# A change to a kernel

A Trainium2 kernel in raw Bass. Each change is traced through the code before it is run; then its result is given, and at the end why.

## The inputs

The reference program's inputs, by name, type and shape:

~~~text
L0_attn_x: float32 [2, 2048, 512]
L0_attn_q_w: float32 [512, 512]
L0_attn_k_w: float32 [32, 512]
L0_attn_v_w: float32 [32, 512]
L0_attn_o_w: float32 [512, 512]
L0_ffn_router_logits: float32 [512, 8]
L0_ffn_gating_einsum: float32 [8, 2, 512, 512]
L0_ffn_linear: float32 [8, 512, 512]
L0_ffn_per_expert_scale: float32 [8]
L0_ffn_router_scale: float32 [512]
L1_attn_W_in: float32 [512, 1536]
L1_attn_b_in: float32 [1536]
L1_attn_W_out: float32 [512, 512]
L1_attn_b_out: float32 [512]
L1_attn_gamma: float32 [512]
L1_attn_beta: float32 [512]
L1_ffn_gate_w: float32 [1408, 512]
L1_ffn_up_w: float32 [1408, 512]
L1_ffn_down_w: float32 [512, 1408]
L1_ffn_gate_s: float32 [1408]
L1_ffn_up_s: float32 [1408]
L1_ffn_down_s: float32 [512]
~~~

## The kernel

This version passes the check below. Parts that the changes do not touch are left out, as marked.

~~~python
from contextlib import ExitStack
import concourse.bass as bass
from concourse import mybir
F32 = mybir.dt.float32
F32R = mybir.dt.float32r
I32 = mybir.dt.int32
U32 = mybir.dt.uint32
ALU = mybir.AluOpType
ACT = mybir.ActivationFunctionType
AX = mybir.AxisListType
P = 128
B, S, D = 2, 2048, 512
T = B * S
NT = T // P
DC = D // P
E, H = 8, 512
# ... lines 17 to 20 left out
HEADS, HD = 16, 32
INTER = 1408
IC = INTER // P
# ... lines 24 to 28 left out
class Memory:
# ... lines 30 to 33 left out
    def sb(self, name, shape, dt=F32):
        return self.ctx.enter_context(self.nc.sbuf_tensor(f"{self.stage}_{name}", shape, dt))
    def ps(self, name, shape, dt=F32):
        return self.ctx.enter_context(self.nc.psum_tensor(f"{self.stage}_{name}_ps", shape, dt))
    def sem(self, name):
        handle = self.nc.alloc_semaphore(f"{self.stage}_{name}_sem")
        self.sems_held.append(handle)
# ... lines 41 to 64 left out
def setup_stage(nc, const):
    with ExitStack() as ctx:
        mem = Memory(nc, ctx, "setup")
        filled, picked = mem.sem("filled"), mem.sem("picked")
        block = ctx.enter_context(nc.Block())
        @block.gpsimd
        def _(pool):
            pool.memset(const["ident"][:], 0.0).then_inc(filled, 1)
            pool.memset(const["before"][:], 1.0).then_inc(filled, 1)
            pool.memset(const["ones"][:], 1.0).then_inc(filled, 1)
# ... lines 75 to 81 left out
def routing_stage(nc, stage, const, x, scale, logits_w, expert_scale, w_experts, box, yn, plan):
    with ExitStack() as ctx:
        mem = Memory(nc, ctx, stage)
# ... lines 85 to 106 left out
        both = lgT[:, (4 + 2 * TOPK) * W:(5 + 2 * TOPK) * W, :].rearrange("p w (e t) -> p (w e) t", t=NT)
# ... lines 108 to 132 left out
        whi_rdy, neg_rdy, wlo_in, next_in = mem.sem("whi_rdy"), mem.sem("neg_rdy"), mem.sems("wlo_in", 2), mem.sem("next_in")
# ... lines 134 to 140 left out
        block = ctx.enter_context(nc.Block())
        def piece(buf, n):
            return buf[:, n * WPIECE:(n + 1) * WPIECE]
        @block.sync
        def _(sp):
            def load(t, k):
                sp.dma_start(xb[:, k, :], x[bass.ds(t * P, P), :]).then_inc(x_in[k], 16)
            for t in range(NX):
                load(t, t)
                sp.sem_inc(y_st[t], 16)
            sp.dma_start(wl[:], logits_w).then_inc(w_in, 16)
            sp.dma_start(rs[:], scale).then_inc(w_in, 16)
# ... lines 153 to 159 left out
            for n in range(2 * WPIECES):
                arrived = raw_in[n] if n < WPIECES else next_in
                sp.dma_start(piece(box["lo"], n).bitcast(F32), w_experts[n // WPIECES, :, n % WPIECES, :]).then_inc(arrived, 16)
# ... lines 163 to 166 left out
        def _(pool):
# ... lines 168 to 193 left out
            for n in range(WPIECES):
                pool.wait_ge(neg_rdy, n + 1)
                pool.dma_start(piece(box["lo"], n).bitcast(F32), box["raw"][:, n % 2, :], accum_op=ALU.add).then_inc(wlo_in[n % 2], 16)
# ... lines 197 to 199 left out
        def _(act):
# ... lines 201 to 203 left out
            def step(t, k, i, last):
# ... lines 205 to 207 left out
                act.activation(yT[:, k % 2, :], tr[:, k % 2, :], ACT.Copy).then_inc(yT_rdy, 1)
                if not (isinstance(t, int) and t == 0):
                    keep(t - 1, (k - 1) % 2)
            def keep(t, k):
                act.wait_ge(lgT_rdy, t + 1)
                act.activation(lgT[0:E, bass.ds(t, 1), :], lgT_ps[k].unsqueeze(1), ACT.Copy).then_inc(lgT_kept, 1)
# ... lines 214 to 219 left out
            act.activation(small["egap"][:], small["gap"][:], ACT.Exp).then_inc(egap_rdy, 1)
            for n in range(WPIECES):
                act.wait_ge(raw_in[n], 16)
                act.activation(piece(box["hi"], n), piece(box["lo"], n).bitcast(F32), ACT.Copy).then_inc(whi_rdy, 1)
# ... lines 224 to 226 left out
                act.activation(box["raw"][:, n % 2, :], piece(box["hi"], n).bitcast(F32), ACT.Copy, scale=-1.0).then_inc(neg_rdy, 1)
        @block.tensor
        def _(pe):
            pe.sem_inc(yT_rdy, 4)
            pe.sem_inc(lgT_kept, 2)
            pe.wait_ge(wr_rdy, DC)
            def turn(t, k):
                pe.wait_ge(y_rdy, t + 1)
                pe.wait_ge(yT_rdy, t + 3)
                for c in range(DC):
                    ins = pe.transpose(tr[:, k % 2, c * P:(c + 1) * P], yb[:, k % NX, c * P:(c + 1) * P], const["ident"][:])
                ins.then_inc(tr_rdy, 1)
# ... lines 239 to 277 left out
        def _(dve):
# ... lines 279 to 298 left out
            def step(t, k, i, last):
# ... lines 300 to 305 left out
                dve.reciprocal(rstd[:, bass.ds(t, 1)], sd[:, bass.ds(t, 1)]).then_inc(rstd_rdy, 1)
# ... lines 307 to 355 left out
            dve.tensor_copy(plan["slot"][:].rearrange("p k t -> p (k t)"), slotf[:])
# ... lines 357 to 393 left out
def expert_stage(nc, stage, const, yn, ys, w_experts, box, plan):
    with ExitStack() as ctx:
        mem = Memory(nc, ctx, stage)
        w_hi, w_lo, raw = box["hi"], box["lo"], box["raw"]
        AHEAD = 4
# ... lines 399 to 409 left out
        at = mem.ps("at", [P, 2, H])
# ... lines 411 to 416 left out
        block = ctx.enter_context(nc.Block())
# ... lines 418 to 420 left out
        def _(pool):
# ... lines 422 to 433 left out
            def refill(j, e):
                with pool.If(e > 0):
# ... lines 436 to 439 left out
                    for n in range(WPIECES):
                        pool.wait_ge(raw_in[n % 2], read * (16 * WPIECES // 2) + 16 * (n // 2 + 1))
                        part = bass.ds(off + n * WPIECE, WPIECE)
                        pool.tensor_tensor(w_hi[:, part], raw[:, n % 2, :], const["ones"][:, 0:1].to_broadcast([P, WPIECE]), ALU.mult).then_inc(hi_w, 1)
# ... lines 444 to 450 left out
            pool.sem_inc(w_rdy, WPIECES)
# ... lines 452 to 455 left out
            for n in range(WPIECES):
                part = slice((WPIECES + n) * WPIECE, (WPIECES + n + 1) * WPIECE)
                raw_part = w_lo[:, part].bitcast(F32)
                pool.tensor_tensor(w_hi[:, part], raw_part, const["ones"][:, 0:1].to_broadcast([P, WPIECE]), ALU.mult).then_inc(hi_next, 1)
# ... lines 460 to 471 left out
        def _(sp):
            sp.sem_inc(st[0], 16)
            sp.sem_inc(st[1], 16)
# ... lines 475 to 481 left out
        def _(pe):
            warm(pe, const, tr[:, 0, 0:P], 10)
            used = pe.value_load(plan["used"][0:1, 0:1], min_val=FULL, max_val=NTL)
            def where_used(j, matmuls, done):
                if isinstance(j, int) and j >= FULL:
                    with pe.If(used > j):
                        matmuls()
                    with pe.Else():
                        pe.sem_inc(done, 1)
# ... lines 491 to 531 left out
            pe.sem_inc(xlo_rdy, 2)
            pe.sem_inc(alo_rdy, 2)
            pe.sem_inc(ac_rdy, 1)
            pe.sem_inc(dn_rdy, 2)
# ... lines 536 to 556 left out
        def _(act):
            def x_part(j, k):
                act.wait_ge(tr_rdy, j + 1)
                act.activation(x_hi[:, k, :], tr[:, k, :], ACT.Copy).then_inc(xhi_rdy, 1)
# ... lines 561 to 563 left out
            def a_part(j, k):
                act.wait_ge(at_rdy, j + 1)
                act.activation(a_hi[:, k, :], at[:, k, :], ACT.Copy).then_inc(ahi_rdy, 1)
            def out(j, k, i):
                act.wait_ge(dn_rdy, j + 3)
                act.wait_ge(st[k], 16 * (i + 1))
                act.activation(ob[:, k, :], dn[:, k, :], ACT.Copy).then_inc(ob_rdy, 1)
# ... lines 571 to 587 left out
        def _(dve):
# ... lines 589 to 594 left out
            def a_part(j, k):
                dve.wait_ge(ahi_rdy, j + 1)
                dve.tensor_tensor(a_lo[:, k, :], at[:, k, :], a_hi[:, k, :].bitcast(F32), ALU.subtract).then_inc(alo_rdy, 1)
# ... lines 598 to 610 left out
class Front:
    def __init__(self, mem, const, x, nx, ny, joined=None, x_new=None, ng=2):
        self.const, self.x, self.nx, self.ny, self.joined, self.x_to, self.ng = const, x, nx, ny, joined, x_new, ng
# ... lines 614 to 643 left out
    def gather(self, pool, begin=0, end=NT):
        ys, plan = self.joined
        for t in range(begin, end):
            if t >= self.ng:
                pool.wait_ge(self.x_rdy, t - self.ng + 1)
            for k in range(TOPK):
                pool.indirect_dma_start(
                    self.gb[:, t % self.ng, k, :], None, ys, bass.IndirectOffsetOnAxis(ap=plan["slot"][:, k, t:t + 1], axis=0),
# ... lines 652 to 670 left out
    def normalise(self, dve, t, k, i, ky, ahead):
# ... lines 672 to 678 left out
        dve.reciprocal(self.rstd[:, k % 2:k % 2 + 1], self.sd[:, k % 2:k % 2 + 1]).then_inc(self.rstd_rdy, 1)
# ... lines 680 to 687 left out
    def free(self, pe):
        pe.sem_inc(self.lo_rdy, 2)
    def turn(self, pe, t, k, ky):
        pe.wait_ge(self.y_rdy, t + 1)
        pe.wait_ge(self.lo_rdy, t + 1)
        for c in range(DC):
            ins = pe.transpose(self.tr[:, k % 2, c * P:(c + 1) * P], self.yb[:, ky, c * P:(c + 1) * P], self.const["ident"][:])
        ins.then_inc(self.tr_rdy, 1)
    def hi(self, act, t, k, to):
        act.wait_ge(self.tr_rdy, t + 1)
        act.activation(to, self.tr[:, k % 2, :].rearrange("p (c m) -> p c m", c=DC), ACT.Copy).then_inc(self.hi_rdy, 1)
# ... lines 699 to 706 left out
def projection_stage(nc, stage, const, x, x_new, joined, q_w, k_w, v_w, q_parts, kst, v, spare):
    with ExitStack() as ctx:
        mem = Memory(nc, ctx, stage)
        ys, plan = joined
        NQ = HEADS * HD
        NG, QC = NT // GA, NQ // P
        NX, NGB, NY, NQB = 8, 6, 2, 4
        AHEAD = GA
# ... lines 715 to 723 left out
        wkv_hi, wkv_lo = mem.sb("wkv_hi", [P, DC, 4 * HD], F32R), mem.sb("wkv_lo", [P, DC, 4 * HD], F32R)
        q_hi, q_lo = mem.sb("q_hi", [P, NQB, QW], F32R), mem.sb("q_lo", [P, NQB, QW], F32R)
        vT = mem.sb("vT", [HD, QW])
        tr = mem.ps("tr", [P, 2, D])
        q_ps = mem.ps("q", [P, 2, QW])
        kv_ps = mem.ps("kv", [P, QW])
        v_ps = mem.ps("v", [P, GA, HD])
# ... lines 731 to 735 left out
        block = ctx.enter_context(nc.Block())
# ... lines 737 to 739 left out
        def _(sp):
            def load(t):
                sp.dma_start(xb[:, t % NX, :], x[bass.ds(t * P, P), :]).then_inc(x_in[t % NX], 16)
            def keep(t):
                sp.wait_ge(sm["x_rdy"], t + 1)
                sp.dma_start(x_new[bass.ds(t * P, P), :], xb[:, t % NX, :]).then_inc(x_st[t % NX], 16)
# ... lines 746 to 749 left out
            def query(s):
                g, m, k = s // QC, s % QC, s % NQB
                sp.wait_ge(sm["qlo_rdy"], s + 1)
                for n, part in enumerate((q_hi, q_lo)):
# ... lines 754 to 756 left out
            for n in range(3):
                sp.dma_start(raw_kv[:, :, n * HD:(n + 1) * HD], k_w).then_inc(sm["kv_in"], 16)
            sp.dma_start(raw_kv[:, :, 3 * HD:], v_w).then_inc(sm["kv_in"], 16)
# ... lines 760 to 765 left out
            for t in range(AHEAD + 3):
                keep(t)
            for s in range(NT):
                if s + AHEAD + 3 < NT:
                    keep(s + AHEAD + 3)
# ... lines 771 to 781 left out
        def _(pool):
            def gather(t):
                if t >= NGB:
                    pool.wait_ge(sm["x_rdy"], t - NGB + 1)
                for k in range(TOPK):
                    pool.indirect_dma_start(
                        gb[:, t % NGB, k, :], None, ys, bass.IndirectOffsetOnAxis(ap=plan["slot"][:, k, t:t + 1], axis=0),
# ... lines 789 to 791 left out
            pool.memset(kst[96:98, :].bitcast(F32), 1.0).then_inc(sm["ones_rdy"], 1)
# ... lines 793 to 796 left out
        def _(pe):
            def turn(t):
                pe.wait_ge(sm["y_rdy"], t + 1)
                if t >= 2:
                    pe.wait_ge(sm["lo_rdy"], t - 1)
                for c in range(DC):
                    ins = pe.transpose(tr[:, t % 2, c * P:(c + 1) * P], yb[:, t % NY, c * P:(c + 1) * P], const["ident"][:])
                ins.then_inc(sm["tr_rdy"], 1)
            def keys_values(g):
# ... lines 806 to 812 left out
                for c in range(DC):
                    for n, (a, b) in enumerate(products((wkv_hi[:, c, :], wkv_lo[:, c, :]), (y_hi[:, g2, c, :], y_lo[:, g2, c, :]))):
                        ins = pe.matmul(kv_ps[:], a, b, start=(c == 0 and n == 0), stop=(c == DC - 1 and n == 2))
                ins.then_inc(sm["kv_rdy"], 1)
            def query(s):
# ... lines 818 to 820 left out
                for c in range(DC):
# ... lines 822 to 824 left out
                    for n, (a, b) in enumerate(products(wq, (y_hi[:, g2, c, :], y_lo[:, g2, c, :]))):
                        ins = pe.matmul(q_ps[:, s % 2, :], a, b, start=(c == 0 and n == 0), stop=(c == DC - 1 and n == 2))
                ins.then_inc(sm["q_rdy"], 1)
            def values(g):
# ... lines 829 to 831 left out
                for j in range(GA):
                    ins = pe.transpose(v_ps[:, j, :], vT[:, j * P:(j + 1) * P], const["ident"][0:HD, 0:HD])
                ins.then_inc(sm["v_rdy"], 1)
            for t in range(AHEAD):
                turn(t)
            keys_values(0)
            for s in range(NT):
                if s + AHEAD < NT:
                    turn(s + AHEAD)
# ... lines 841 to 846 left out
        def _(act):
# ... lines 848 to 852 left out
            def normalise(t):
# ... lines 854 to 856 left out
                act.activation(yb[:, t % NY, :], xb[:, t % NX, :], ACT.Identity, bias=shift[:, t % 2:t % 2 + 1], scale=rs[:, t % 2:t % 2 + 1]).then_inc(sm["y_rdy"], 1)
            def high(t):
# ... lines 859 to 861 left out
                act.activation(tile_of(y_hi, t), tr[:, t % 2, :].rearrange("p (c m) -> p c m", c=DC), ACT.Copy).then_inc(sm["hi_rdy"], 1)
            def weights_kv():
                act.wait_ge(sm["kv_in"], 64)
                act.activation(wkv_hi[:], raw_kv, ACT.Copy).then_inc(sm["kvhi_rdy"], 1)
            def weights_q(c):
                act.wait_ge(w_in[c], 16)
                act.activation(wq_hi[:, c, :], raw_q[:, c, :], ACT.Copy).then_inc(sm["qwhi_rdy"], 1)
            def keys_values(g):
                act.wait_ge(sm["kv_rdy"], g + 1)
                act.activation(kst[0:3 * HD, g * QW:(g + 1) * QW], kv_ps[0:3 * HD, :], ACT.Copy).then_inc(sm["khi_rdy"], 1)
                if g:
                    act.wait_ge(sm["v_rdy"], g)
                act.activation(vT[:], kv_ps[3 * HD:, :], ACT.Copy).then_inc(sm["vT_rdy"], 1)
            def values(g):
                act.wait_ge(sm["v_rdy"], g + 1)
                act.activation(v[:, g * GA:(g + 1) * GA, :], v_ps[:], ACT.Copy).then_inc(sm["v_kept"], 1)
            def query(s):
# ... lines 879 to 882 left out
                act.activation(q_hi[:, k, :], q_ps[:, s % 2, :], ACT.Copy).then_inc(sm["qhi_rdy"], 1)
# ... lines 884 to 919 left out
        def _(dve):
# ... lines 921 to 932 left out
            def scales(t):
# ... lines 934 to 937 left out
                dve.reciprocal(rs[:, k:k + 1], sd[:, k:k + 1]).then_inc(sm["rs_rdy"], 1)
# ... lines 939 to 949 left out
            def keys(g):
                dve.wait_ge(sm["khi_rdy"], g + 1)
                kl = kst[HD:2 * HD, g * QW:(g + 1) * QW]
                dve.tensor_tensor(kl, kv_ps[HD:2 * HD, :], kl.bitcast(F32), ALU.subtract).then_inc(sm["klo_rdy"], 1)
# ... lines 954 to 969 left out
            scales(3)
            weights_q(0)
            low(1)
            weights_q(1)
            low(2)
            weights_q(2)
            low(3)
            weights_q(3)
            front(4)
            front(5)
            scales(4)
            front(6)
            scales(5)
            for s in range(NT):
                if s + AHEAD + 3 < NT:
                    front(s + AHEAD + 3)
                if s + AHEAD + 2 < NT:
                    scales(s + AHEAD + 2)
                if s + AHEAD < NT:
                    low(s + AHEAD)
                if s % QC == 1:
                    keys(s // QC)
                if s:
                    query(s - 1)
            query(NT - 1)
QT = S // P
# ... lines 996 to 1002 stand in the diff
HPAIRS = PAIRS // 2
QUADS = (1, 3, 5)
LAG_QUAD = 3
# ... lines 1006 to 1012 stand in the diff
        mem = Memory(nc, ctx, stage)
        qst = mem.sb("qst", [P, 2, HEADS, P], F32R)
        pt = mem.sb("pt", [P, RING, HALF * P])
        pairs = mem.sb("pairs", [P, HPAIRS, HALF * P])
        mx = mem.sb("mx", [P, HEADS, KBLOCKS])
        neg = mem.sb("neg", [P, HALF])
        msplit = mem.sb("msplit", [P, 2, HALF], F32R)
# ... lines 1020 to 1035 stand in the diff
        BATCHES = N * UNITS // BATCH
        PIECES_ALL = 2 * N * UNITS
# ... lines 1038 to 1043 stand in the diff
                for lag in (LAG_QUAD, LAG_SUM):
                    half, j = divmod(p - lag, HPAIRS)
                    if 0 <= half < HALVES and (j in QUADS if lag == LAG_QUAD else j > QUADS[-1]):
                        due.append((half, j))
            return due
        def sums_until(half, j):
            return half * SUMS + (QUADS.index(j | 1) + 1 if j <= QUADS[-1] else len(QUADS) + j - QUADS[-1])
        @block.sync
        def _(sp):
            def load(x):
                n, h = divmod(x, 2)
                k = n % 2
                for r, part in enumerate((0, 0, 1)):
                    src = q_parts[part, h * HALF * HD:(h + 1) * HALF * HD, n * P:(n + 1) * P].rearrange("(h d) q -> d h q", d=HD)
                    sp.dma_start(qst[r * HD:(r + 1) * HD, k, h * HALF:(h + 1) * HALF, :].bitcast(F32), src).then_inc(q_in[k][h], 16)
            def maxima(x):
                n, h = divmod(x, 2)
                sp.wait_ge(mT_kept, x + 1)
                for part in range(2):
                    row = KROWS + part
                    sp.dma_start(qst[row:row + 1, n % 2, h * HALF:(h + 1) * HALF, :].bitcast(F32),
                                 mT[part * HALF:(part + 1) * HALF, :]).then_inc(m_in[h], 16)
            for x in range(4):
                load(x)
            for c in range(DC):
                sp.dma_start(raw[:, c, :], o_w[:, c, :]).then_inc(w_in, 16)
            maxima(0)
            for x in range(HALVES):
                if x + 1 < HALVES:
                    maxima(x + 1)
                if x + 4 < HALVES:
                    sp.wait_ge(s_rdy, HPIECES * (x + 1))
# ... lines 1076 to 1084 stand in the diff
                kt, g = divmod(r, 2)
                if r == 0:
                    pe.wait_ge(m_in[h], n * 32 + 32)
# ... lines 1088 to 1094 stand in the diff
                n, h = divmod(half, 2)
# ... lines 1096 to 1124 stand in the diff
                else:
# ... lines 1126 to 1157 stand in the diff
            act.sem_inc(pair_rdy, RING // 2)
# ... lines 1159 to 1164 stand in the diff
                if g == 0:
# ... lines 1166 to 1172 stand in the diff
                pool.wait_ge(whi_rdy, c + 1)
                pool.tensor_tensor(w_lo[:, c, :], raw[:, c, :], w_hi[:, c, :].bitcast(F32), ALU.subtract)
            for p in range(N * PAIRS):
# ... lines 1176 to 1182 stand in the diff
                    pool.dma_start(pairs[:, j - 1, :], pairs[:, j, :], accum_op=ALU.add).then_inc(quad_in[QUADS.index(j)], 16)
        @block.vector
        def _(dve):
            dve.sem_inc(mT_rdy, 1)
            def maxi(a):
                half, r = divmod(a, HPIECES)
# ... lines 1189 to 1198 stand in the diff
                dve.wait_ge(neg_rdy, 2 * half + 2)
                dve.tensor_tensor(msplit[:, 1, :], neg[:], msplit[:, 0, :].bitcast(F32), ALU.subtract).then_inc(ms_rdy, 1)
            def keep(half):
                n, h = divmod(half, 2)
# ... lines 1203 to 1249 stand in the diff
        NX = 4
        a_hi = mem.sb("a_hi", [P, 2, D], F32R)
        a_lo = mem.sb("a_lo", [P, 2, D], F32R)
        xb = mem.sb("xb", [P, NX, D])
        ob = mem.sb("ob", [P, 2, D])
        pr = mem.ps("pr", [P, 2, D])
        x_in, st = mem.sems("x_in", NX), mem.sems("st", 2)
        hi_rdy, lo_rdy, pr_rdy, ob_rdy = (mem.sem(n) for n in ("hi_rdy", "lo_rdy", "pr_rdy", "ob_rdy"))
        block = ctx.enter_context(nc.Block())
        def rows(t):
            return attn[:, bass.ds(t, 1)].rearrange("p a h m -> p a (h m)")
        @block.sync
        def _(sp):
            def load(t, k):
                sp.dma_start(xb[:, k, :], x[bass.ds(t * P, P), :]).then_inc(x_in[k], 16)
            for k in range(2):
                sp.sem_inc(st[k], 16)
            for t in range(NX):
                load(t, t)
            def step(t, k, i, last):
                sp.wait_ge(ob_rdy, t + 3)
                sp.dma_start(x_new[bass.ds(t * P, P), :], ob[:, k % 2, :]).then_inc(st[k % 2], 16)
                if not last:
                    load(t + NX, k)
            looped(sp, NT, NX, step)
            for k in range(2):
                sp.wait_ge(st[k], 16 * (NT // 2 + 1))
        @block.scalar
        def _(act):
            act.sem_inc(pr_rdy, 2)
            def step(t, k, i, last):
                act.wait_ge(pr_rdy, t + 1)
                act.activation(a_hi[:, k % 2, :].unsqueeze(1), rows(t), ACT.Copy).then_inc(hi_rdy, 1)
# ... lines 1283 to 1298 left out
        def _(pe):
            pe.sem_inc(ob_rdy, 2)
            def step(t, k, i, last):
                pe.wait_ge(lo_rdy, t + 1)
                pe.wait_ge(ob_rdy, t + 1)
                for c in range(DC):
                    cut = slice(c * P, (c + 1) * P)
                    for n, (a, b) in enumerate(products((a_hi[:, k % 2, cut], a_lo[:, k % 2, cut]), (w_hi[:, c, :], w_lo[:, c, :]))):
# ... lines 1307 to 1311 left out
def ffn_stage(nc, stage, const, x, x_new, joined, w_gate, w_up, w_down, gate_s, up_s, down_s, x_out):
    with ExitStack() as ctx:
        mem = Memory(nc, ctx, stage)
# ... lines 1315 to 1322 left out
        HALVES = -(-IC // 2)
        rb, ob = mem.sb("rb", [P, GF, D]), mem.sb("ob", [P, GF, D])
        gs, us, ds_ = mem.sb("gs", [P, IC]), mem.sb("us", [P, IC]), mem.sb("ds", [P, D])
        diff, total, flag = mem.sb("diff", [P, 3 * HALVES]), mem.sb("total", [P, 1]), mem.sb("flag", [1, 1], I32)
        gu = mem.ps("gu", [P, 2, 2, FW])
        dn = mem.ps("dn", [P, GF, D])
# ... lines 1329 to 1333 left out
        gu_rdy, sg_rdy, h_rdy, hhi_rdy, hlo_rdy, dn_rdy, o_half, o_rdy = (
            mem.sem(n) for n in ("gu_rdy", "sg_rdy", "h_rdy", "hhi_rdy", "hlo_rdy", "dn_rdy", "o_half", "o_rdy"))
        block = ctx.enter_context(nc.Block())
        NG = NT // GF
        res = x_new if joined else x
        AHEAD = 3
# ... lines 1340 to 1354 left out
        def _(sp):
# ... lines 1356 to 1376 left out
            for g in range(NG):
                for j in range(GF):
                    sp.wait_ge(o_rdy, g * GF + (j + 1))
# ... lines 1380 to 1384 left out
                for j in range(GF):
                    sp.wait_ge(o_rdy, g * GF + (j + 3))
# ... lines 1387 to 1409 left out
        def _(pe):
            f.free(pe)
            pe.sem_inc(h_rdy, 2)
            pe.sem_inc(o_rdy, 2)
            pe.sem_inc(hlo_rdy, 2)
            def turn(g):
                for j in range(GF):
                    f.turn(pe, g * GF + j, j, j)
            def passes(a, b, low):
                return [(x, y) for x, y, is_low in zip(*zip(*products(a, b)), (False, True, False)) if low or not is_low]
            def up(g, g2, m, low):
                k = (g2 * IC + m) % 2
                pe.wait_ge(h_rdy, g * IC + (m + 1))
                for q, (hi, lo) in enumerate(((wg_hi, wg_lo), (wu_hi, wu_lo))):
                    for c in range(DC):
                        ab = passes((y_hi[:, g2, c, :], y_lo[:, g2, c, :]), (hi[:, m, c * P:(c + 1) * P], lo[:, m, c * P:(c + 1) * P]), low)
                        for n, (y, w) in enumerate(ab):
                            ins = pe.matmul(gu[:, k, q, :], w, y, start=(c == 0 and n == 0), stop=(c == DC - 1 and n == len(ab) - 1))
                ins.then_inc(gu_rdy, 1)
            def compare():
                pe.wait_ge(diff_rdy, 2)
                pe.wait_ge(h_rdy, IC + 1)
                pe.matmul(gu[0:1, 1, 0, 0:1], const["ones"][:, 0:1], total[:], start=True, stop=True).then_inc(diff_rdy, 1)
            def down(g, j, low, first=False):
                pe.wait_ge(o_rdy, g * GF + (j + 1))
                for m in range(IC):
# ... lines 1436 to 1443 left out
                    for n, (a, b) in enumerate(ab):
                        ins = pe.matmul(dn[:, j, :], a, b, start=(m == 0 and n == 0), stop=(m == IC - 1 and n == len(ab) - 1))
                ins.then_inc(dn_rdy, 1)
            def step(g, g2, low):
# ... lines 1448 to 1450 left out
                if exists(g + 1):
                    turn(g + 1)
# ... lines 1453 to 1455 left out
            turn(0)
# ... lines 1457 to 1461 left out
            turn(1)
# ... lines 1463 to 1474 left out
        def _(act):
# ... lines 1476 to 1478 left out
            def high(m):
                act.wait_ge(gu_in[m], 32)
                act.activation(wu_hi[:, m, :], raw_u[:, m, :], ACT.Copy).then_inc(whi_u, 1)
# ... lines 1482 to 1491 left out
            def gate(g, m):
                k = (g * IC + m) % 2
                act.wait_ge(gu_rdy, g * IC + (m + 1))
                act.activation(sg[:, k, :], gu[:, k, 0, :], ACT.Silu, scale=gs[:, m:m + 1]).then_inc(sg_rdy, 1)
            def part(g, m):
                act.wait_ge(h_rdy, g * IC + (m + 3))
                act.activation(h_hi[:, m, :], hf[:, (g * IC + m) % 2, :], ACT.Copy).then_inc(hhi_rdy, 1)
# ... lines 1499 to 1525 left out
            for q in range(HALVES):
                if q == HALVES - 2:
# ... lines 1528 to 1545 left out
        def _(dve):
# ... lines 1547 to 1567 left out
            def output(g, j):
                dve.wait_ge(dn_rdy, g * GF + (j + 1))
                if g:
                    dve.wait_ge(st[j], 16 * g)
                dve.tensor_tensor(ob[:, j, :], dn[:, j, :], ds_[:], ALU.mult).then_inc(o_half, 1)
                dve.wait_ge(o_half, g * GF + (j + 1))
                dve.wait_ge(r_in[j], 16 * (g + 1))
                dve.tensor_tensor(ob[:, j, :], ob[:, j, :], rb[:, j, :], ALU.add).then_inc(o_rdy, 1)
# ... lines 1576 to 1618 left out
            dve.wait_ge(cmp_rdy, 3 * HALVES)
            dve.tensor_reduce(total[:], diff[:], AX.X, ALU.add).then_inc(diff_rdy, 1)
# ... lines 1621 to 1641 left out
def keyvalue_stage(nc, stage, const, x, w_kv, w_qT, w_out, b_kv, b_q, b_out, gamma, beta, beta_row, angles, x_out):
    with ExitStack() as ctx:
        mem = Memory(nc, ctx, stage)
# ... lines 1645 to 1672 left out
        asum, half, afac = mem.sb("asum", [P, DC]), mem.sb("half", [P, 1]), mem.sb("afac", [P, DC])
# ... lines 1674 to 1684 left out
        block = ctx.enter_context(nc.Block())
        SUMS_AT, PARTS_AT = NB, NB + 2
        LATE_PARTS = 2
        LEAD = 3
        @block.sync
        def _(sp):
# ... lines 1691 to 1704 left out
            for t in range(NT):
                if t + LEAD + 2 < NT:
                    sp.wait_ge(sm["y2_rdy"], t + LEAD + 1)
# ... lines 1708 to 1735 left out
        def _(pe):
            def turn(t):
                k = t % 2
                pe.wait_ge(sm["y2_rdy"], t + 1)
                if t >= 2:
                    pe.wait_ge(sm["yT_rdy"], t - 1)
                    pe.wait_ge(sm["tlo_rdy"], t - 1)
                for c in range(DC):
                    ins = pe.transpose(tr[:, k, c * P:(c + 1) * P], y2[:, k, c * P:(c + 1) * P], const["ident"][:])
                ins.then_inc(sm["tr_rdy"], 1)
# ... lines 1746 to 1770 left out
            def sums(b):
                pe.wait_ge(sm["acc_rdy"], (b + 1) * NB)
                if b:
                    pe.wait_ge(sm["a_kept"], b)
                for c in range(DC):
                    ins = pe.matmul(a_ps[:, c:c + 1], acc[:, b, c * P:(c + 1) * P], const["ones"][:, 0:1], start=True, stop=True)
                ins.then_inc(sm["a_rdy"], 1)
# ... lines 1778 to 1793 left out
            def out(t):
# ... lines 1795 to 1807 left out
                ins.then_inc(sm["o_rdy"], 1)
# ... lines 1809 to 1856 left out
        def _(act):
            def roots(t):
# ... lines 1859 to 1863 left out
                act.activation(sd[:, k, 1:2], mv[:, k, 1:2], ACT.Sqrt, bias=eps2[:], scale=1.0 + LN_EPS).then_inc(sm["sd_rdy"], 1)
            def normalise(t):
# ... lines 1866 to 1869 left out
                act.activation(y2[:, k, :], xb[:, k, :], ACT.Identity, bias=shift_x[:, t, 1:2], scale=rs[:, k, 1:2]).then_inc(sm["y2_rdy"], 1)
            def high(t):
# ... lines 1872 to 1875 left out
                act.activation(t_hi[:, k, :], tr[:, k, :], ACT.Copy).then_inc(sm["thi_rdy"], 1)
            def keep(t):
                act.activation(yT[:, t, :], tr[:, t % 2, :], ACT.Copy).then_inc(sm["yT_rdy"], 1)
            def weight(c):
                act.wait_ge(w_in[c], 16)
                act.activation(wk_hi[:, c, :], raw[:, 2 * c:2 * c + 2, :].rearrange("p h d -> p (h d)"), ACT.Copy, scale=gam[:, c:c + 1]).then_inc(sm["whi_rdy"], 1)
# ... lines 1882 to 1890 left out
            def mixed(b, m):
                act.wait_ge(sm["m_rdy"], b * DC + m + 1)
                act.activation(m_hi[b][:, m, :], m_ps[:], ACT.Copy, scale=gam[:, m:m + 1]).then_inc(sm["mhi_rdy"], 1)
            def high_again(t):
                if t < 2:
                    act.wait_ge(sm["kv_rdy"], NT - 1 + t)
                else:
                    act.wait_ge(sm["o_rdy"], t - 1)
                act.activation(t_hi[:, t % 2, :], yT[:, t, :], ACT.Copy).then_inc(sm["ohi_rdy"], 1)
# ... lines 1900 to 1929 left out
            def whole(t):
                act.wait_ge(xs_in[t % NX], 16 * (t // NX + 1))
                act.wait_ge(sm["scale_rdy"], t + 1)
                act.activation(xb[:, t % NX, :], xb[:, t % NX, :], ACT.Identity, bias=shift_x[:, t, 0:1], scale=scale_x[:, t:t + 1]).then_inc(sm["xy_rdy"], 1)
# ... lines 1934 to 1942 left out
        def _(dve):
# ... lines 1944 to 1952 left out
            def scales(t):
# ... lines 1954 to 1957 left out
                dve.reciprocal(rs[:, k, :], sd[:, k, :]).then_inc(sm["rs_rdy"], 1)
# ... lines 1959 to 1984 left out
            def gather(t):
                k, b = t % 2, t // NB
                dve.wait_ge(sm["nrm_rdy"], t + 1)
                dve.reciprocal(rn[:], nrm[:, k, :]).then_inc(sm["rn_rdy"], 1)
# ... lines 1989 to 1997 left out
            def shares(b):
                dve.wait_ge(sm["a_rdy"], b + 1)
                dve.tensor_copy(asum[:], a_ps[:]).then_inc(sm["a_kept"], 1)
                dve.wait_ge(sm["a_kept"], b + 1)
                dve.tensor_scalar(half[:], asum[:, 0:1], 0.25, 0.5, ALU.mult, ALU.add).then_inc(sm["half_rdy"], 1)
                dve.tensor_scalar(afac[:, 2:DC], asum[:, 2:DC], 0.5, 0.5, ALU.mult, ALU.add).then_inc(sm["af_rdy"], 1)
                dve.wait_ge(sm["half_rdy"], b + 1)
                dve.scalar_tensor_tensor(afac[:, 0:1], asum[:, 1:2], 0.25, half[:], ALU.mult, ALU.add).then_inc(sm["af_rdy"], 1)
                dve.scalar_tensor_tensor(afac[:, 1:2], asum[:, 1:2], -0.25, half[:], ALU.mult, ALU.add).then_inc(sm["af_rdy"], 1)
                dve.wait_ge(sm["af_rdy"], 3 * (b + 1))
                dve.wait_ge(sm["wo_in"], 48)
                if b:
                    dve.wait_ge(sm["b_rdy"], b)
                for c in range(DC):
                    dve.tensor_scalar(aw[:, c, :], wo[:, c, :], afac[:, c:c + 1], None, ALU.mult).then_inc(sm["aw_rdy"], 1)
            def query_bias(t):
# ... lines 2014 to 2019 left out
                elif 4 + DC <= t < 4 + 2 * DC:
                    c = t - 4 - DC
                    dve.wait_ge(sm["weighed_rdy"], DC)
                    dve.tensor_reduce(qb[:, c:c + 1], weighed[:, c, :], AX.X, ALU.add).then_inc(sm["qsum_rdy"], 1)
                elif t == 4 + 2 * DC:
# ... lines 2025 to 2027 left out
                    for c in range(DC):
                        dve.tensor_scalar(qb_w[:, c, :], const["ones"][:], qb[:, c:c + 1], None, ALU.mult).then_inc(sm["qbw_rdy"], 1)
# ... lines 2030 to 2042 left out
            for c in range(DC):
                dve.tensor_scalar(bet_w[:, c, :], const["ones"][:], bet[:, c:c + 1], None, ALU.mult).then_inc(sm["bet_rdy"], 1)
# ... lines 2045 to 2081 left out
            for t in range(NT):
                b, k, o = t // NB, t % 2, t % 4
                dve.wait_ge(sm["o_rdy"], t + 1)
# ... lines 2085 to 2101 left out
def build(nc, a, out):
    def scratch(name, shape):
        return nc.dram_tensor(name, shape, F32, kind="Internal").ap()
# ... lines 2105 to 2107 left out
    with ExitStack() as ctx:
        mem = Memory(nc, ctx, "all")
        const = {"ident": mem.sb("ident", [P, P]), "before": mem.sb("before", [P, P]), "ones": mem.sb("ones", [P, P]), "eps": mem.sb("eps", [P, 1])}
        plan = {"slot": mem.sb("slot", [P, TOPK, NT], U32), "weight": mem.sb("weight", [P, TOPK, NT])}
# ... lines 2112 to 2124 left out
        with ExitStack() as attended:
            outputs = Memory(nc, attended, "attended")
            attn = outputs.sb("attn", [P, NT, 2, 2 * P])
            ow_hi, ow_lo = outputs.sb("ow_hi", [P, DC, D], F32R), outputs.sb("ow_lo", [P, DC, D], F32R)
            with ExitStack() as attention:
                held = Memory(nc, attention, "attention")
                kst, v = held.sb("kst", [P, T], F32R), held.sb("v", [P, NT, HD])
# ... lines 2132 to 2176 left out
~~~

## The check

Each version is built for the chip and then run in the instruction-level simulator with its race detector on. The run must end, and the outputs must be finite and agree with the reference within bounds. A version can fail by a data race, a semaphore race, a deadlock, NaN or inf, wrong values, a read of memory that it has not written, or a refusal by the build. The simulator fills memory that was never written with NaN and refuses most reads of bytes that still belong to an earlier tile.

## Change 1, to the kernel above

~~~diff
--- before.py
+++ after.py
@@ -996,7 +996,7 @@
 HALF = HEADS // 2
 UNITS = 2 * QT
 BATCH = 4
-BANKS = 3
+SBANKS, MBANKS = 3, 4
 LEAD = 24
 RING = 8
 PAIRS = UNITS // 2
@@ -1006,7 +1006,6 @@
 LAG_SUM = 2
 KBLOCKS = S // (4 * P)
 PIECES = 4
-TURN_AT = 4
 KROWS = 3 * HD
 def attention_stage(nc, stage, const, q_parts, kst, v, attn, o_w, w_hi, w_lo):
     with ExitStack() as ctx:
@@ -1020,16 +1019,18 @@
         mT = mem.sb("mT", [2 * HALF, P])
         inv = mem.sb("inv", [P, 2 * P])
         raw = mem.sb("raw", [P, DC, D])
-        sc = mem.ps("sc", [P, BANKS, 4 * P])
-        am = mem.ps("am", [P, BANKS, 4 * P])
-        pv = mem.ps("pv", [P, 2, 2, 2 * P])
+        kept = mem.sb("kept", [P, 2, 2, 2 * P])
+        sc = mem.ps("sc", [P, SBANKS, 4 * P])
+        am = mem.ps("am", [P, MBANKS, 4 * P])
+        pv = mem.ps("pv", [P, 2, 2 * P])
         q_in = [mem.sems(f"q_in{k}_", 2) for k in range(2)]
         m_in = mem.sems("m_in", 2)
         quad_in = mem.sems("quad_in", len(QUADS))
         w_in, whi_rdy = mem.sem("w_in"), mem.sem("whi_rdy")
-        am_rdy, mx_rdy, neg_rdy, ms_rdy, mT_rdy, mT_kept, s_rdy, p_rdy, pv_rdy, pair_rdy, sum_rdy, inv_rdy, o_rdy = (
+        am_rdy, mx_rdy, neg_rdy, ms_rdy, mT_rdy, mT_kept, s_rdy, p_rdy, pv_rdy, pair_rdy, sum_rdy, inv_rdy, o_rdy, vals_kept, sums_kept = (
             mem.sem(n) for n in ("am_rdy", "mx_rdy", "neg_rdy", "ms_rdy", "mT_rdy", "mT_kept", "s_rdy",
-                                 "p_rdy", "pv_rdy", "pair_rdy", "sum_rdy", "inv_rdy", "o_rdy"))
+                                 "p_rdy", "pv_rdy", "pair_rdy", "sum_rdy", "inv_rdy", "o_rdy",
+                                 "vals_kept", "sums_kept"))
         block = ctx.enter_context(nc.Block())
         N = B * QT
         HALVES = 2 * N
@@ -1038,6 +1039,18 @@
         HPIECES = 2 * QT
         PER_HALF = QT // BATCH
         SUMS = len(QUADS) + HPAIRS - 1 - QUADS[-1]
+        AHEAD = 2 * BATCH + SBANKS
+        def turn_due(c, i):
+            half, at = divmod(c + 2, PER_HALF)
+            return half if at == 0 and i == 3 and half < HALVES else None
+        am_use = []
+        for c in range(-LEAD // BATCH, BATCHES):
+            for i in range(2 * BATCH):
+                if 2 * (c * BATCH + LEAD) + i < PIECES_ALL:
+                    am_use.append(("max", 2 * (c * BATCH + LEAD) + i))
+                if turn_due(c, i) is not None:
+                    am_use.append(("turn", turn_due(c, i)))
+        am_slot = {use: k for k, use in enumerate(am_use)}
         def batch_sums(c):
             due = []
             for p in range(c * BATCH // 2, (c + 1) * BATCH // 2):
@@ -1076,9 +1089,13 @@
                     load(x + 4)
         @block.tensor
         def _(pe):
-            pe.sem_inc(mx_rdy, BANKS)
-            pe.sem_inc(p_rdy, BANKS)
-            pe.sem_inc(o_rdy, 2)
+            pe.sem_inc(p_rdy, SBANKS)
+            def am_bank(use):
+                k = am_slot[use]
+                if k >= MBANKS:
+                    kind, which = am_use[k - MBANKS]
+                    pe.wait_ge(mx_rdy if kind == "max" else mT_kept, which + 1)
+                return k % MBANKS
             def score(s):
                 half, r = divmod(s, HPIECES)
                 n, h = divmod(half, 2)
@@ -1088,7 +1105,7 @@
                 pe.wait_ge(p_rdy, s + 1)
                 hh = h * HALF + g * 4
                 o = (n // QT) * S + kt * P
-                pe.matmul(sc[:, s % BANKS, :], kst[0:KROWS + 2, o:o + P], qst[0:KROWS + 2, n % 2, hh:hh + 4, :],
+                pe.matmul(sc[:, s % SBANKS, :], kst[0:KROWS + 2, o:o + P], qst[0:KROWS + 2, n % 2, hh:hh + 4, :],
                           start=True, stop=True).then_inc(s_rdy, 1)
             def maxi(a):
                 half, r = divmod(a, HPIECES)
@@ -1096,29 +1113,24 @@
                 hd, block = divmod(r, KBLOCKS)
                 if r == 0:
                     pe.wait_ge(q_in[n % 2][h], (n // 2) * 48 + 48)
-                pe.wait_ge(mx_rdy, a + 1)
+                bank = am_bank(("max", a))
                 o = (n // QT) * S + block * 4 * P
-                pe.matmul(am[:, a % BANKS, :], qst[0:KROWS, n % 2, h * HALF + hd, :], kst[0:KROWS, o:o + 4 * P],
+                pe.matmul(am[:, bank, :], qst[0:KROWS, n % 2, h * HALF + hd, :], kst[0:KROWS, o:o + 4 * P],
                           start=True, stop=True).then_inc(am_rdy, 1)
             def turn(half):
-                h = half % 2
                 pe.wait_ge(ms_rdy, half + 1)
-                pe.wait_ge(o_rdy, half + 1)
-                pe.transpose(pv[0:2 * HALF, h, 0, 0:P], msplit[:].rearrange("p s h -> p (s h)").bitcast(F32),
+                bank = am_bank(("turn", half))
+                pe.transpose(am[0:2 * HALF, bank, 0:P], msplit[:].rearrange("p s h -> p (s h)").bitcast(F32),
                              const["ident"][:]).then_inc(mT_rdy, 1)
             def values(u):
                 half, kt = divmod(u, QT)
-                n, h = divmod(half, 2)
-                if kt == 0:
-                    pe.wait_ge(o_rdy, half + 1)
-                    pe.wait_ge(mT_kept, half + 1)
-                pe.wait_ge(p_rdy, BANKS + 2 * u + 2)
+                n = half // 2
+                pe.wait_ge(p_rdy, SBANKS + 2 * u + 2)
                 for j in range(4):
-                    ins = pe.matmul(pv[HD * j:HD * (j + 1), h, 0, :], v[:, (n // QT) * QT + kt, :], pt[:, u % RING, 2 * P * j:2 * P * (j + 1)],
+                    ins = pe.matmul(pv[HD * j:HD * (j + 1), 0, :], v[:, (n // QT) * QT + kt, :], pt[:, u % RING, 2 * P * j:2 * P * (j + 1)],
                                     start=(kt == 0), stop=(kt == QT - 1), skip_group_check=True)
                 ins.then_inc(pv_rdy, 1)
             def sums(half, j):
-                h = half % 2
                 if j in QUADS:
                     pe.wait_ge(quad_in[QUADS.index(j)], 16 * (half + 1))
                     slot = j - 1
@@ -1126,32 +1138,35 @@
                     pe.wait_ge(pair_rdy, RING // 2 + half * HPAIRS + j + 1)
                     slot = j
                 for i in range(4):
-                    ins = pe.matmul(pv[HD * i:HD * (i + 1), h, 1, :], const["ones"][:, 0:HD], pairs[:, slot, 2 * P * i:2 * P * (i + 1)],
+                    ins = pe.matmul(pv[HD * i:HD * (i + 1), 1, :], const["ones"][:, 0:HD], pairs[:, slot, 2 * P * i:2 * P * (i + 1)],
                                     start=False, stop=(j == HPAIRS - 1), skip_group_check=True)
                 ins.then_inc(sum_rdy, 1)
-            for a in range(2 * LEAD):
-                maxi(a)
-                if a == HPIECES + 2 * TURN_AT:
-                    turn(0)
-            for s in range(BANKS):
-                score(s)
-            for c in range(BATCHES):
+            for c in range(-LEAD // BATCH, BATCHES):
+                if c == 0:
+                    for s in range(SBANKS):
+                        score(s)
                 for i in range(2 * BATCH):
-                    a, s = 2 * (c * BATCH + LEAD) + i, 2 * c * BATCH + BANKS + i
+                    a, s = 2 * (c * BATCH + LEAD) + i, 2 * c * BATCH + SBANKS + i
                     if a < PIECES_ALL:
                         maxi(a)
-                    if s < PIECES_ALL:
+                    if turn_due(c, i) is not None:
+                        turn(turn_due(c, i))
+                    if c >= 0 and s < PIECES_ALL:
                         score(s)
-                    half, at = divmod(c + 2, PER_HALF)
-                    if at == 0 and i == 1 and half < HALVES:
-                        turn(half)
-                for half, j in batch_sums(c):
-                    sums(half, j)
+                if c < 0:
+                    continue
+                half, at = divmod(c, PER_HALF)
+                if at == 0 and half:
+                    pe.wait_ge(vals_kept, half)
+                if at == 1 and half:
+                    pe.wait_ge(sums_kept, half)
+                for done, j in batch_sums(c):
+                    sums(done, j)
                 for u in range(c * BATCH, (c + 1) * BATCH):
                     values(u)
-            for c in range(BATCHES, BATCHES + max(LAG_QUAD, LAG_SUM)):
-                for half, j in batch_sums(c):
-                    sums(half, j)
+            pe.wait_ge(vals_kept, HALVES)
+            for done, j in batch_sums(BATCHES):
+                sums(done, j)
         @block.scalar
         def _(act):
             act.sem_inc(pv_rdy, RING)
@@ -1159,6 +1174,17 @@
             act.wait_ge(w_in, 16 * DC)
             for c in range(DC):
                 act.activation(w_hi[:, c, :], raw[:, c, :], ACT.Copy).then_inc(whi_rdy, 1)
+            def keep_values(half):
+                if half >= 2:
+                    act.wait_ge(o_rdy, half - 1)
+                act.wait_ge(pv_rdy, RING + QT * (half + 1))
+                act.activation(kept[:, half % 2, 0, :], pv[:, 0, :], ACT.Copy).then_inc(vals_kept, 1)
+            def keep_sums(half):
+                if half >= 2:
+                    act.wait_ge(inv_rdy, PIECES * (half - 1))
+                act.wait_ge(sum_rdy, SUMS * (half + 1))
+                act.wait_ge(pv_rdy, RING + min(QT * (half + 1) + BATCH, N * UNITS))
+                act.activation(kept[:, half % 2, 1, :], pv[:, 1, :], ACT.Copy).then_inc(sums_kept, 1)
             for s in range(PIECES_ALL):
                 u, g = divmod(s, 2)
                 act.wait_ge(s_rdy, s + 1)
@@ -1166,7 +1192,15 @@
                     act.wait_ge(pv_rdy, u + 1)
                     if u % 2 == 0:
                         act.wait_ge(pair_rdy, u // 2 + 1)
-                act.activation(pt[:, u % RING, g * 4 * P:(g + 1) * 4 * P], sc[:, s % BANKS, :], ACT.Exp, scale=HD ** -0.5).then_inc(p_rdy, 1)
+                act.activation(pt[:, u % RING, g * 4 * P:(g + 1) * 4 * P], sc[:, s % SBANKS, :], ACT.Exp, scale=HD ** -0.5).then_inc(p_rdy, 1)
+                c, i = divmod(s + 1 - AHEAD, 2 * BATCH)
+                half, at = divmod(c, PER_HALF)
+                if i == 0 and at == PER_HALF - 1:
+                    keep_values(half)
+                if i == 0 and at == 0 and half > 0:
+                    keep_sums(half - 1)
+            keep_values(HALVES - 1)
+            keep_sums(HALVES - 1)
         @block.gpsimd
         def _(pool):
             for c in range(DC):
@@ -1176,7 +1210,7 @@
                 half, j = divmod(p, HPAIRS)
                 if half:
                     pool.wait_ge(sum_rdy, sums_until(half - 1, j))
-                pool.wait_ge(p_rdy, BANKS + 4 * p + 4)
+                pool.wait_ge(p_rdy, SBANKS + 4 * p + 4)
                 pool.tensor_tensor(pairs[:, j, :], pt[:, 2 * p % RING, :], pt[:, (2 * p + 1) % RING, :], ALU.add).then_inc(pair_rdy, 1)
                 if j in QUADS:
                     pool.wait_ge(pair_rdy, RING // 2 + p + 1)
@@ -1189,10 +1223,10 @@
                 hd, block = divmod(r, KBLOCKS)
                 hh = (half % 2) * HALF + hd
                 dve.wait_ge(am_rdy, a + 1)
-                dve.tensor_reduce(mx[:, hh, block:block + 1], am[:, a % BANKS, :], AX.X, ALU.max).then_inc(mx_rdy, 1)
+                dve.tensor_reduce(mx[:, hh, block:block + 1], am[:, am_slot["max", a] % MBANKS, :], AX.X, ALU.max).then_inc(mx_rdy, 1)
             def split(half):
                 h = half % 2
-                dve.wait_ge(mx_rdy, BANKS + HPIECES * (half + 1))
+                dve.wait_ge(mx_rdy, HPIECES * (half + 1))
                 dve.tensor_reduce(neg[:], mx[:, h * HALF:(h + 1) * HALF, :], AX.X, ALU.max, negate=True).then_inc(neg_rdy, 1)
                 dve.wait_ge(mT_rdy, half + 1)
                 dve.tensor_reduce(msplit[:, 0, :], mx[:, h * HALF:(h + 1) * HALF, :], AX.X, ALU.max, negate=True).then_inc(neg_rdy, 1)
@@ -1203,47 +1237,38 @@
                 dve.wait_ge(mT_rdy, half + 2)
                 if half:
                     dve.wait_ge(m_in[1 - h], n * 32 + (32 if h else 0))
-                dve.tensor_copy(mT[:], pv[0:2 * HALF, h, 0, 0:P]).then_inc(mT_kept, 1)
+                dve.tensor_copy(mT[:], am[0:2 * HALF, am_slot["turn", half] % MBANKS, 0:P]).then_inc(mT_kept, 1)
             def shares(half, piece):
                 if piece == 0:
-                    dve.wait_ge(sum_rdy, SUMS * (half + 1))
-                    dve.wait_ge(o_rdy, half + 2)
+                    dve.wait_ge(sums_kept, half + 1)
+                    if half:
+                        dve.wait_ge(o_rdy, half)
                 cut = slice(2 * P // PIECES * piece, 2 * P // PIECES * (piece + 1))
-                dve.reciprocal(inv[:, cut], pv[:, half % 2, 1, cut]).then_inc(inv_rdy, 1)
+                dve.reciprocal(inv[:, cut], kept[:, half % 2, 1, cut]).then_inc(inv_rdy, 1)
             def output(half):
                 n, h = divmod(half, 2)
                 dve.wait_ge(inv_rdy, PIECES * (half + 1))
-                dve.tensor_tensor(attn[:, n, h, :], pv[:, h, 0, :], inv[:], ALU.mult).then_inc(o_rdy, 1)
-            for a in range(2 * LEAD):
-                maxi(a)
-                if a == HPIECES - 1:
-                    split(0)
-                if a == HPIECES + 2 * TURN_AT:
-                    keep(0)
-            for c in range(BATCHES):
+                dve.wait_ge(vals_kept, half + 1)
+                dve.tensor_tensor(attn[:, n, h, :], kept[:, h, 0, :], inv[:], ALU.mult).then_inc(o_rdy, 1)
+            for c in range(-LEAD // BATCH, BATCHES):
                 for i in range(2 * BATCH):
                     a = 2 * (c * BATCH + LEAD) + i
                     if a < PIECES_ALL:
                         maxi(a)
-                    half, at = divmod(c + 2, PER_HALF)
-                    if at == 0 and i == 3 and half < HALVES:
-                        keep(half)
-                    half, at = divmod(c - PER_HALF, PER_HALF)
-                    if half < 0:
-                        continue
-                    if at == 0 and i == 2 * BATCH - 1:
-                        for piece in range(PIECES - 1):
-                            shares(half, piece)
-                    if at == 1 and i == 5:
-                        shares(half, PIECES - 1)
-                    if at == 1 and i == 2 * BATCH - 1:
+                    if turn_due(c, i) is not None:
+                        keep(turn_due(c, i))
+                half, at = divmod(c + 3, PER_HALF)
+                if c >= 0 and at == 0 and half < HALVES or c == PER_HALF - LEAD // BATCH - 1:
+                    split(half)
+                half, at = divmod(c - PER_HALF - 1, PER_HALF)
+                if half >= 0:
+                    shares(half, at)
+                    if at == PIECES - 1:
                         output(half)
-                half, at = divmod(c + 3, PER_HALF)
-                if at == 0 and half < HALVES:
-                    split(half)
-            for piece in range(PIECES):
-                shares(HALVES - 1, piece)
-            output(HALVES - 1)
+            for half in range((BATCHES - PER_HALF - 1) // PER_HALF, HALVES):
+                for piece in range(max(0, BATCHES - PER_HALF * (half + 1) - 1), PIECES):
+                    shares(half, piece)
+                output(half)
 def output_stage(nc, stage, const, attn, w_hi, w_lo, x, x_new):
     with ExitStack() as ctx:
         mem = Memory(nc, ctx, stage)
~~~

### Trace

1. Hunks in order.
- Constants: BANKS becomes SBANKS 3 and MBANKS 4; TURN_AT goes.
- Memory: `kept` [P,2,2,256] is added in SBUF; `am` grows to 4 banks; `pv` shrinks to [P,2,256]; semaphores `vals_kept` and `sums_kept` are added.
- Schedule: `AHEAD`, `turn_due`, `am_use` and `am_slot` are added.
- PE: `am_bank` replaces the mx_rdy credit; `turn` writes an `am` bank; `values` and `sums` write the single `pv`; the loop starts at `-LEAD // BATCH`; waits on the kept semaphores are added; one tail batch remains.
- ACT: `keep_values` and `keep_sums` are added, placed by `divmod(s + 1 - AHEAD, 2 * BATCH)`.
- Pool: renamed constant only.
- DVE: `maxi` and `keep` use `am_slot`; `split` drops the BANKS offset; `shares` and `output` read `kept`; new loop and tail.

2. Numbers. QT=16, UNITS=32, N=32, HALVES=64, HPIECES=32, PER_HALF=4, BATCHES=256, PIECES_ALL=2048, SUMS=3+8-1-5=5, AHEAD=11. The batch loop runs c from -24//4 = -6 to 255.

3. PSUM space. `sc` takes 3 banks, `am` 4, and `pv` 2·256·4 = 2048 bytes, so 1. The total is 8 banks, as before (3+3+2). `kept` adds 4 KiB per partition; the SBUF total cannot be formed.

4. Shared `pv` bank: does `start=(kt == 0)` clear bits that sums still need? `batch_sums` places j=1 at c=4·half+2, j=3 at 4·half+3, and j=5,6,7 at 4·(half+1). At that last batch, sums are issued before `values` of the new half. The Trainium skill's PSUM page says first_mm clears bits and not data, over the bank and the written quadrants, so the old sums stay readable and the new half's first sum overwrites. This closes for the middle of the run.

5. `keep_sums` in the middle waits `sum_rdy` 5(half+1) and `pv_rdy` 8+16(half+1)+4, which is all of batch 4(half+1). PE then waits `sums_kept` before the values of the next batch. PE writes only `sc` and `am` meanwhile, so there is no collision. The tail `batch_sums(256)` covers p=512 and 513, which give j=5,6,7 of half 63. Complete.

6. `turn_due(c, i)` at the first trips. It computes `divmod(c + 2, PER_HALF)`. At c=-2 it gives (0, 0), the intended turn 0. Does any earlier c also give at == 0? At c=-6, c+2=-4 and divmod(-4, 4) = (-1, 0). The test is `half if at == 0 and i == 3 and half < HALVES`; -1 < 64 holds, so the function returns -1, which is not None. Nothing in the function excludes a negative half.

7. Following it into `am_use`: c=-6 gives max 0, 1, 2, 3, then ("turn", -1) in slot 4, then max 4. PE therefore executes maxi(0..3) in banks 0..3 and then `turn(-1)`. `pe.wait_ge(ms_rdy, half + 1)` waits for 0 and passes. `am_bank(("turn", -1))` waits mx_rdy ≥ 1, which is the reduce of piece 0, and returns bank 0. Then `pe.transpose(am[0:2 * HALF, bank, 0:P], msplit[:]...)` reads `msplit`.

8. Who has written `msplit` by then? Its writers are in `split`: the tensor_reduce into `msplit[:, 0, :]` and the subtract into `msplit[:, 1, :]`. DVE's first split comes from `c == PER_HALF - LEAD // BATCH - 1`, so c = 4-6-1 = -3, after piece 31. turn(-1) needs only pieces 0..3 and one reduce. Could PE be delayed until after split(0)? PE has nothing before turn(-1) that waits on later DVE work: the first four `am` slots need no wait and slot 4 needs one reduce. On any realistic timing the transpose reads `msplit` before its first write, some 28 reduces early. `msplit` was allocated by this stage, so its bytes are either never written or an earlier tensor's.

9. DVE side of the same trip. After maxi(3) comes `keep(-1)`. `dve.wait_ge(mT_rdy, half + 2)` waits for 1, and `dve.sem_inc(mT_rdy, 1)` already gave that. So the copy of `am[0:16, 0, 0:128]` is not ordered after the transpose into bank 0: a race between PE's write and DVE's read, possible shortly after the msplit read. It also raises `mT_kept` to 1, so SP's `maxima(0)` can send `mT` before the real maxima. Slot 8 of `am` waits `mT_kept` ≥ 0, which is no protection.

10. Remaining: `keep_values` on ACT. After s=2, s+1-11 = -8 and divmod(-8, 8) = (-1, 0); divmod(-1, 4) = (-1, 3), so i == 0 and at == 3. `keep_values(-1)` is emitted. It waits pv_rdy ≥ 8, given by ACT's own `sem_inc(pv_rdy, RING)`, and copies `pv[:, 0, :]`. values(0) comes after score(10) on PE, which waits `p_rdy` 11, i.e. exp 7, behind this copy. So `pv` is certainly unwritten at this read: a second read of unwritten memory, here PSUM, later in time than turn(-1).

11. The extra `vals_kept` increment. In the middle, PE's batch scores depend on exps behind the keep in ACT's strict FIFO, so order survives. At the end, `pe.wait_ge(vals_kept, HALVES)` is met one keep early, and sums(63, 5..7) may write the `pv` bank while keep_values(63) reads it. That would be a bank conflict, far later.

12. `split(half)` for real halves: c+3 = 4·half, at c=1 for half 1; pieces up to 2(4+24)+7 = 63 are done, so mx_rdy 64 is reachable. DVE tail: (256-5)//4 = 62, and shares(62) start at piece max(0, 256-252-1) = 3, since c=255 did piece 2. No fault there.

13. Ranking. First met is turn(-1) reading `msplit` at PE's fifth step of the stage, with no producer before it. Next is the unordered keep(-1) read of `am` bank 0, then keep_values(-1) on unwritten `pv`, then the final bank conflict. The forecast is a read of unwritten memory, with a data race as the nearest alternative.

Verdict before the run: it reads memory that it has not written, or goes out of bounds (chance of passing: 3 in 100).

### Result

The version failed with a data race.

~~~text
PsumBankConflict: PSUM bank conflict (core 0): DVE READ(attend_am_ps) and the earlier PE WRITE(attend_am_ps) both use PSUM bank 3, partitions 0-31, and nothing orders them: the earlier instruction is PE instruction #4043 and engine DVE is only synchronized with PE instructions through #4042.
Prior Instruction I-8111 :  PE Matmult wait:S[attend_mx_rdy_sem]>=1 out=[dt.float32@attend_am_ps_set:[[2048, 16], [1, 128]]] in=[dt.float32@all_ident_set:[[128, 128], [1, 128]], dt.float32@attend_msplit_set:[[16, 128], [1, 16]]] start_tensor_calc=True stop_tensor_calc=True is_transpose=True tile_size=(128, 32) tile_position=(0, 0)  update:S[attend_mT_rdy_sem]++1
Current Instruction I-31484 : DVE TensorCopy wait:S[attend_m_in0_sem]>=0 out=[dt.float32@attend_mT_set:[[128, 16], [1, 128]]] in=[dt.float32@attend_am_ps_set:[[2048, 16], [1, 128]]]  update:S[attend_mT_kept_sem]++1
~~~

## Trying a fix

Step 9 found this race: PE's transpose waiting mx_rdy>=1 is turn(-1), DVE's copy waiting m_in0>=0 is keep(-1), and bank 3 is `am` bank 0 behind three `sc` banks. Half -1 must be excluded from `turn_due`, and from the `keep_values` call of step 10.

~~~diff
--- before.py
+++ after.py
@@ -1043,5 +1043,5 @@
         def turn_due(c, i):
             half, at = divmod(c + 2, PER_HALF)
-            return half if at == 0 and i == 3 and half < HALVES else None
+            return half if at == 0 and i == 3 and 0 <= half < HALVES else None
         am_use = []
         for c in range(-LEAD // BATCH, BATCHES):
@@ -1196,5 +1196,5 @@
                 c, i = divmod(s + 1 - AHEAD, 2 * BATCH)
                 half, at = divmod(c, PER_HALF)
-                if i == 0 and at == PER_HALF - 1:
+                if i == 0 and at == PER_HALF - 1 and half >= 0:
                     keep_values(half)
                 if i == 0 and at == 0 and half > 0:
~~~

The schedule, PE and DVE share `turn_due`, so all three drop half -1 and `am_slot` stays consistent. Turn 0 then follows split 0, and `vals_kept` reaches 64 only with the last real half. The remaining risk is the shared `pv` bank: old sums must stay readable after the next half clears the written-bits. The counts of waits otherwise close, so a pass is likely. Chance of passing: 85 in 100.

The patched version passed the check.

The pass confirms that no half -1 is left to set off the reported pair; this version was not run on a chip. The two guards were run only together, so the one before `keep_values` is not proven alone: it rests on step 10's arithmetic. The patch cures the fault, adds no wait and gives up no overlap or part of the change. Old sums in the shared `pv` bank, the risk forecast, came out within bounds.

## Why change 1 failed

Python's `divmod` rounds down, so an upper bound alone admits half -1 once c may be negative. Before the change the batch loops began at c = 0, and the warm-up called `turn(0)` and `keep(0)` by name, so the quotient of `c + 2` was never negative.

The rule is that when two engines access one bank and quadrant, the later access must wait, directly or through a chain, for an increment that comes no earlier than the end of the access that must come first; DVE's own starting credit orders nothing on PE. A chip would be exposed too: by the Trainium skill's PSUM page, TensorE and VectorE overlapping in one bank and quadrant raise a collision error and mostly spoil the read.

The trace in hindsight. Steps 6, 7 and 9 found the cause and the reported pair. Step 13 went wrong by ranking "turn(-1) reading `msplit`" first, resting on step 8. Step 8 left open whether those bytes were never written or an earlier tensor's, and the ranking took them to stop the run.

The message lists that transpose as the earlier instruction, so its read of `msplit` did not stop the run. The current instruction is the copy of `keep(-1)`. Step 9 had already shown that its `mT_rdy` wait is met by DVE's own credit, so the order is missing on every schedule, whatever the timing.

The second fault, `keep_values(-1)` in step 10 with the early `vals_kept` of step 11, follows from the code, but the first run did not report it. The patched version lacks it, through `and half >= 0`. The words "certainly unwritten" in step 10 go too far, as the ranking did with `msplit`: the code shows only that no instruction of this stage has written `pv` by then, and an earlier stage may have written that bank.

To carry over. When a batch index can go negative, because its loop starts below zero or because an offset such as `AHEAD` is subtracted, evaluate every `divmod` guard on the negative values: an upper bound alone admits half -1, and waits offset by an initial credit can then be met already. Between two engines' accesses to one bank and quadrant, an ordering missing from the semaphores should be ranked as certain to be reported, unless another fault stops the run first, even where timing looks favourable.
